# A change to a kernel

A Trainium2 kernel in raw Bass. Each change is traced through the code before it is run; then its result is given, and at the end why.

## The inputs

From the reference program:

~~~python
kernel_name = 'mk_rec_standalone_d1_rec_r8_06926e'
_drawn_inputs = setup_inputs
def setup_inputs(seed: int=0):
    np.random.seed(seed)
    _w = jnp.asarray
    def _rec_inputs():
        import jax
        import jax.numpy as jnp
        _rk = jax.random.key(seed)
        r_inputs = -0.000292821 + 1.00034 * jax.random.normal(jax.random.fold_in(_rk, 1), (1024, 32, 64), jnp.float32)
        return r_inputs
    r_inputs = _rec_inputs()
    def _L0_rec_setup():
        import jax, jax.numpy as jnp
        import numpy as np
        B, F_SIZE, DIM = (256, 32, 64)
        LAYER_SIZES = (128, 128)
        def _cin_forward(inputs, Ws, bs):
            batch, _, dim = inputs.shape
            x0 = inputs
            h = inputs
            finals = []
            n_layers = len(Ws)
            for i in range(n_layers):
                H = h.shape[1]
                M = x0.shape[1]
                z = jnp.einsum('bhd,bmd->bhmd', h, x0).reshape(batch, H * M, dim)
                out = jnp.einsum('bcd,oc->bod', z, Ws[i]) + bs[i][None, :, None]
                out = jax.nn.relu(out)
                size = Ws[i].shape[0]
                if i != n_layers - 1:
                    h = out[:, :size // 2, :]
                    finals.append(out[:, size // 2:, :])
                else:
                    finals.append(out)
            result = jnp.concatenate(finals, axis=1)
            return jnp.sum(result, axis=-1)
        key = jax.random.key(seed)
        k1, k2, k3 = jax.random.split(key, 3)
        inputs = jax.random.normal(k1, (B, F_SIZE, DIM), dtype=jnp.float32)
        W0 = jax.random.normal(k2, (128, F_SIZE * F_SIZE), dtype=jnp.float32) * 0.03
        b0 = jnp.zeros((128,), dtype=jnp.float32)
        W1 = jax.random.normal(k3, (128, 64 * F_SIZE), dtype=jnp.float32) * 0.03
        b1 = jnp.zeros((128,), dtype=jnp.float32)
        return {'inputs': inputs, 'W0': W0, 'b0': b0, 'W1': W1, 'b1': b1}
    _L0_rec_all = _L0_rec_setup()
    _L0_rec_in = {k: v for k, v in _L0_rec_all.items() if k in ('W0', 'b0', 'W1', 'b1')}
    del _L0_rec_all
    return {'r_inputs': r_inputs, 'L0_rec_W0': _L0_rec_in['W0'], 'L0_rec_b0': _L0_rec_in['b0'], 'L0_rec_W1': _L0_rec_in['W1'], 'L0_rec_b1': _L0_rec_in['b1']}
def setup_inputs(seed=0):
    import zlib
    import numpy as np
    out = dict(_drawn_inputs(seed))
    spreads = {'L0_rec_b0': (0.0, 0.1), 'L0_rec_b1': (0.0, 0.1)}
    factors = {}
    for name, (base, spread) in spreads.items():
        noise = np.random.default_rng([zlib.crc32(name.encode()), seed]).standard_normal(out[name].shape)
        drawn = base * np.exp(spread * noise) if base else spread * noise
        out[name] = jnp.asarray(drawn.astype(out[name].dtype))
    for name, factor in factors.items():
        out[name] = (out[name] * factor).astype(out[name].dtype)
    return out
~~~

## The kernel

This version passes the check below.

~~~python
from contextlib import ExitStack
import concourse.bass as bass
from concourse import mybir
F32 = mybir.dt.float32
F32R = mybir.dt.float32r
ALU = mybir.AluOpType
ACT = mybir.ActivationFunctionType
AX_X = mybir.AxisListType.X
P = 128
N = 512
H = 64
DIM = 64
BPC = N // DIM
BODY = 4
LEAD = 3
RING = 4
GPC = 5
SPLIT1 = 3
SPLIT0 = 1
assert LEAD < BODY and (BODY * GPC) % RING == 0
PAIRS = 40
COPY1, COPY2, COPY3 = [(0, 0, 40)], [(40, 0, 24), (104, 24, 16)], [(64, 0, 40)]
def past(count, n):
    return not isinstance(count, int) or count >= n
def build(nc, fields, spread, w0, w0swap, w1, takes, b0, b1, outT):
    S = fields.shape[1]
    CHUNKS = S // N
    BATCH = S // DIM
    assert CHUNKS % BODY == 0
    with ExitStack() as ctx:
        def sb(name, shape, dt=F32):
            return ctx.enter_context(nc.sbuf_tensor(name, shape, dt))
        def ps(name, shape):
            return ctx.enter_context(nc.psum_tensor(name, shape, F32))
        def sem(name):
            return ctx.enter_context(nc.semaphore(name))
        qv = sb("qv", [P, BODY, 5, N])
        au = sb("au", [P, 2, 2, N])
        z = sb("z", [P, RING, 4, N])
        zh = sb("zh", [P, RING, SPLIT1, N], F32R)
        zl = sb("zl", [P, RING, SPLIT1, N], F32R)
        pair_h = sb("pair_h", [P, 2, N], F32R)
        pair_l = sb("pair_l", [P, N], F32R)
        h = sb("h", [H, 2, N])
        p_sb = sb("p_sb", [P, 2, 4, N])
        r1 = sb("r1", [P, N])
        staged_w1 = p_sb[:, 1].rearrange("p i n -> p (i n)").rearrange("p (s o) -> p s o", o=P)
        staged = z[:, RING - 1].rearrange("p s n -> p (s n)").rearrange("p (s o) -> p s o", o=P)
        staged_w0, staged_w0swap = staged[:, 0:5], staged[:, 5:10]
        w0f = sb("w0f", [P, 5, P])
        w0h = sb("w0h", [P, 5, P], F32R)
        w0l = sb("w0l", [P, 5, P], F32R)
        wuv_low = sb("wuv_low", [P, P])
        wuv = sb("wuv", [P, P], F32R)
        w1f = sb("w1f", [P, 4, P])
        w1h = sb("w1h", [P, 16, P], F32R)
        w1l = sb("w1l", [P, 16, P], F32R)
        takes_sb = sb("takes_sb", [P, 2])
        b0_sb = sb("b0_sb", [P, 1])
        b1_sb = sb("b1_sb", [P, 1])
        sum0 = sb("sum0", [P, BATCH + BODY * BPC])
        sum1 = sb("sum1", [P, BATCH])
        p_ps = ps("p_ps", [P, 4, N])
        au_ps = ps("au_ps", [P, 2, N])
        out0 = ps("out0", [P, N])
        out1 = ps("out1", [P, N])
        w0_loaded = sem("w0_loaded")
        w1_loaded = sem("w1_loaded")
        qv_loaded = [sem(f"qv_loaded{s}") for s in range(BODY)]
        au_loaded = [sem(f"au_loaded{s}") for s in range(BODY)]
        w0f_ready = sem("w0f_ready")
        w0h_ready = sem("w0h_ready")
        w0l_ready = sem("w0l_ready")
        w1h_ready = sem("w1h_ready")
        w1l_ready = sem("w1l_ready")
        au_ready = sem("au_ready")
        z_ready = sem("z_ready")
        zh_ready = sem("zh_ready")
        zl1_ready = sem("zl1_ready")
        zl0_ready = sem("zl0_ready")
        pair_ready = sem("pair_ready")
        pair_h_ready = sem("pair_h_ready")
        pair_l_ready = sem("pair_l_ready")
        group_done = sem("group_done")
        layer0_done = sem("layer0_done")
        h_ready = sem("h_ready")
        p_spread = [sem(f"p_spread{s}") for s in range(2)]
        p_ready = sem("p_ready")
        r1_ready = sem("r1_ready")
        sum0_ready = sem("sum0_ready")
        sum1_ready = sem("sum1_ready")
        stored = sem("stored")
        block = ctx.enter_context(nc.Block())
        def is_last(c, n=1):
            return isinstance(c, int) and c >= CHUNKS - n
        def leads(c):
            return LEAD + (min(c, CHUNKS - LEAD) if isinstance(c, int) else c)
        def group1(c, j):
            return 4 * c + leads(c) + j
        def slot1(c, k, j):
            return (group1(c, j) if isinstance(c, int) else k * GPC + LEAD + j) % RING
        def group0(c):
            return c if isinstance(c, int) and c < LEAD else c * GPC + 4 - 4 * LEAD
        def slot0(c, k):
            return (group0(c) if isinstance(c, int) else k * GPC + 4 - 4 * LEAD) % RING
        def run(eng, chunk):
            for k in range(BODY):
                chunk(k, k)
            with eng.Fori(BODY, CHUNKS - BODY, BODY) as base:
                for k in range(BODY):
                    chunk(base + k, k)
            for k in range(BODY):
                chunk(CHUNKS - BODY + k, k)
        def next_(k, n=1):
            return (k + n) % BODY
        @block.sync
        def _(sp):
            def load_au(c, k):
                if past(c, 2):
                    sp.wait_ge(au_ready, c - 1)
                sp.dma_start(au[:, k % 2], spread[0:2, :, bass.ds(c * N, N)].rearrange("a p n -> p a n")).then_inc(au_loaded[k], 16)
            def load_qv(c, k):
                if past(c, BODY):
                    sp.wait_ge(z_ready, (c - BODY) * GPC + LEAD + 4)
                sp.dma_start(qv[:, k, 0:4], bass.AP(fields.tensor, c * N, [[0, 16], [4 * S, 8], [S, 4], [1, N]])).then_inc(qv_loaded[k], 16)
                sp.dma_start(qv[:, k, 4], spread[2, :, bass.ds(c * N, N)]).then_inc(qv_loaded[k], 16)
            def spread_h(c, k):
                sp.wait_ge(h_ready, c + 1)
                for i in range(4):
                    sp.dma_start(p_sb[:, k % 2, i], h[i:H:4, k % 2].unsqueeze(1).to_broadcast([H // 4, 8, N])).then_inc(p_spread[k % 2], 16)
            def chunk(c, k):
                if not past(c, LEAD):
                    load_qv(c, k)
                if not is_last(c):
                    load_au(c + 1, next_(k))
                if isinstance(c, int) and c == 3:
                    sp.wait_ge(w1l_ready, 1)
                if past(c, 2):
                    spread_h(c - 2, next_(k, -2))
                if past(c, LEAD):
                    load_qv(c, k)
            sp.dma_start(staged_w0, w0).then_inc(w0_loaded, 16)
            sp.dma_start(staged_w0swap, w0swap).then_inc(w0_loaded, 16)
            load_au(0, 0)
            run(sp, chunk)
            spread_h(CHUNKS - 2, BODY - 2)
            spread_h(CHUNKS - 1, BODY - 1)
            sp.wait_ge(sum0_ready, CHUNKS)
            sp.wait_ge(sum1_ready, CHUNKS)
            sp.dma_start(outT[0:64, :], sum0[H:P, 0:BATCH]).then_inc(stored, 16)
            sp.dma_start(outT[64:192, :], sum1[:, :]).then_inc(stored, 16)
            sp.wait_ge(stored, 32)
        @block.scalar
        def _(act):
            act.dma_start(takes_sb[:], takes).then_inc(w0_loaded, 16)
            act.dma_start(b0_sb[:], b0).then_inc(w0_loaded, 16)
            def fetch(c, k):
                act.wait_ge(au_loaded[k], 16 * (c // BODY + 1))
                if past(c, 1):
                    act.wait_ge(pair_l_ready, 2 * c)
                nc.scalar.activation(au_ps[:], au[:, k % 2], ACT.Copy).then_inc(au_ready, 1)
            def high(group, slot, split):
                act.wait_ge(z_ready, group + 1)
                nc.scalar.activation(zh[:, slot, 0:split], z[:, slot, 0:split], ACT.Copy).then_inc(zh_ready, 1)
            def high1(c, k, i):
                high(group1(c, i), slot1(c, k, i), SPLIT1)
            def high0(c, k):
                high(group0(c), slot0(c, k), SPLIT0)
            def high_pair(c):
                act.wait_ge(pair_ready, c + 1)
                if past(c, 1):
                    act.wait_ge(layer0_done, c)
                nc.scalar.activation(pair_h[:], au_ps[:], ACT.Copy).then_inc(pair_h_ready, 1)
            def relu_h(c, k):
                act.wait_ge(layer0_done, c + 1)
                nc.scalar.activation(h[:, k % 2], out0[0:H], ACT.Relu, bias=b0_sb[0:H]).then_inc(h_ready, 1)
            def fetch_p(c, k, half):
                if half == 0:
                    act.wait_ge(p_spread[k % 2], 4 * 16 * (c // 2 + 1))
                if past(c, 1):
                    act.wait_ge(z_ready, group1(c - 1, 2 * half + 1) + 1)
                some = slice(2 * half, 2 * half + 2)
                nc.scalar.activation(p_ps[:, some], p_sb[:, k % 2, some], ACT.Copy).then_inc(p_ready, 1)
            def sums0(c):
                for b in range(BPC):
                    row = out0[H:P, b * DIM:(b + 1) * DIM]
                    last = nc.scalar.activation(row, row, ACT.Relu, bias=b0_sb[H:P],
                                                accum_out=sum0[H:P, bass.ds(c * BPC + b, 1)])
                last.then_inc(sum0_ready, 1)
            def relu1(c):
                act.wait_ge(group_done, group1(c, 3) + 1)
                if past(c, 1):
                    act.wait_ge(sum1_ready, c)
                nc.scalar.activation(r1[:], out1[:], ACT.Relu, bias=b1_sb[:]).then_inc(r1_ready, 1)
            fetch(0, 0)
            act.wait_ge(w0f_ready, 1)
            nc.scalar.activation(w0h[:], w0f[:], ACT.Copy).then_inc(w0h_ready, 1)
            high0(0, 0)
            high_pair(0)
            fetch(1, 1)
            high0(1, 1)
            relu_h(0, 0)
            high_pair(1)
            sums0(0)
            fetch(2, 2)
            high0(2, 2)
            act.wait_ge(w1_loaded, 3 * 16)
            nc.scalar.activation(w1h[:], staged_w1, ACT.Copy).then_inc(w1h_ready, 1)
            relu_h(1, 1)
            sums0(1)
            high_pair(2)
            fetch_p(0, 0, 0)
            fetch_p(0, 0, 1)
            def chunk(c, k):
                high1(c, k, 0)
                if not is_last(c, LEAD):
                    fetch(c + LEAD, next_(k, LEAD))
                if past(c, 1):
                    relu1(c - 1)
                high1(c, k, 1)
                if not is_last(c, 2):
                    relu_h(c + 2, next_(k, 2))
                if not is_last(c):
                    fetch_p(c + 1, next_(k), 0)
                high1(c, k, 2)
                high1(c, k, 3)
                if not is_last(c, 2):
                    sums0(c + 2)
                if not is_last(c, LEAD):
                    high0(c + LEAD, next_(k, LEAD))
                    high_pair(c + LEAD)
                if not is_last(c):
                    fetch_p(c + 1, next_(k), 1)
            run(act, chunk)
            relu1(CHUNKS - 1)
        @block.gpsimd
        def _(pool):
            pool.wait_ge(qv_loaded[0], 2 * 16)
            for dst, src in ((staged_w1, w1), (b1_sb[:], b1), (w1f[:], w1.rearrange("p (i j) o -> p i j o", i=4)[:, :, 3])):
                pool.dma_start(dst, src).then_inc(w1_loaded, 16)
            def chunk(c, k):
                for i in range(4):
                    slot = slot1(c, k, i)
                    pool.wait_ge(zh_ready, group1(c, i) + 1)
                    nc.gpsimd.tensor_tensor(zl[:, slot], z[:, slot, 0:SPLIT1], zh[:, slot].bitcast(F32), ALU.subtract).then_inc(zl1_ready, 1)
            run(pool, chunk)
        @block.vector
        def _(dve):
            def products0(c, k):
                slot = slot0(c, k)
                dve.wait_ge(qv_loaded[k], 2 * 16 * (c // BODY + 1))
                dve.wait_ge(au_ready, c + 1)
                if past(c, LEAD):
                    dve.wait_ge(group_done, group0(c) - RING + 1)
                nc.vector.tensor_tensor(z[:, slot, 0:3], au_ps[:, 0].unsqueeze(1).to_broadcast([P, 3, N]), qv[:, k, 0:3], ALU.mult).then_inc(z_ready, 1)
            def products_pair(c, k):
                dve.wait_ge(z_ready, group0(c) + 1)
                nc.vector.tensor_tensor(au_ps[:], au_ps[:], qv[:, k, 3:5], ALU.mult).then_inc(pair_ready, 1)
            def products1(c, k, i):
                slot = slot1(c, k, i)
                if i % 2 == 0:
                    dve.wait_ge(p_ready, 2 * c + i // 2 + 1)
                if past(group1(c, i), RING):
                    dve.wait_ge(group_done, group1(c, i) - RING + 1)
                nc.vector.tensor_tensor(z[:, slot], p_ps[:, i].unsqueeze(1).to_broadcast([P, 4, N]), qv[:, k, 0:4], ALU.mult).then_inc(z_ready, 1)
            def low0(c, k):
                slot = slot0(c, k)
                dve.wait_ge(zh_ready, group0(c) + 1)
                nc.vector.tensor_tensor(zl[:, slot, 0:SPLIT0], z[:, slot, 0:SPLIT0], zh[:, slot, 0:SPLIT0].bitcast(F32), ALU.subtract).then_inc(zl0_ready, 1)
            def low_pair(c):
                dve.wait_ge(pair_h_ready, c + 1)
                nc.vector.tensor_tensor(pair_h[64:64 + PAIRS, 1], au_ps[64:64 + PAIRS, 1], pair_h[64:64 + PAIRS, 1].bitcast(F32), ALU.subtract).then_inc(pair_l_ready, 1)
                nc.vector.tensor_tensor(pair_l[:], au_ps[:, 0], pair_h[:, 0].bitcast(F32), ALU.subtract).then_inc(pair_l_ready, 1)
            def sums1(c):
                dve.wait_ge(r1_ready, c + 1)
                nc.vector.tensor_reduce(sum1[:, bass.ds(c * BPC, BPC)], r1[:].rearrange("p (b d) -> p b d", d=DIM), AX_X, ALU.add).then_inc(sum1_ready, 1)
            dve.wait_ge(w0_loaded, 4 * 16)
            nc.vector.tensor_tensor(w0f[:], staged_w0, staged_w0swap, ALU.add).then_inc(w0f_ready, 1)
            dve.wait_ge(w0h_ready, 1)
            nc.vector.tensor_tensor(w0l[:], w0f[:], w0h[:].bitcast(F32), ALU.subtract).then_inc(w0l_ready, 1)
            dve.wait_ge(w0l_ready, 1)
            nc.vector.tensor_scalar(wuv_low[:], w0l[:, 4].bitcast(F32), takes_sb[:, 1:2], None, ALU.mult).then_inc(w0l_ready, 1)
            dve.wait_ge(w0l_ready, 2)
            nc.vector.scalar_tensor_tensor(wuv[:], w0h[:, 4].bitcast(F32), takes_sb[:, 0:1], wuv_low[:], ALU.mult, ALU.add).then_inc(w0l_ready, 1)
            products0(0, 0)
            products_pair(0, 0)
            low0(0, 0)
            low_pair(0)
            products0(1, 1)
            products_pair(1, 1)
            low0(1, 1)
            low_pair(1)
            products0(2, 2)
            products_pair(2, 2)
            dve.wait_ge(w1h_ready, 1)
            nc.vector.tensor_tensor(w1l[:], staged_w1, w1h[:].bitcast(F32), ALU.subtract).then_inc(w1l_ready, 1)
            low0(2, 2)
            low_pair(2)
            def chunk(c, k):
                products1(c, k, 0)
                if past(c, 1) and not is_last(c, 2):
                    low0(c + 2, next_(k, 2))
                    low_pair(c + 2)
                products1(c, k, 1)
                products1(c, k, 2)
                products1(c, k, 3)
                if past(c, 1):
                    sums1(c - 1)
                if not is_last(c, LEAD):
                    products0(c + LEAD, next_(k, LEAD))
                    products_pair(c + LEAD, next_(k, LEAD))
            run(dve, chunk)
            sums1(CHUNKS - 1)
        @block.tensor
        def _(pe):
            def contract1(c, k, i):
                slot = slot1(c, k, i)
                if i == 0 and past(c, 1):
                    pe.wait_ge(r1_ready, c)
                pe.wait_ge(zh_ready, group1(c, i) + 1)
                for j in range(SPLIT1):
                    nc.tensor.matmul(out1[:], w1h[:, 4 * i + j], zh[:, slot, j], start=i == 0 and j == 0, stop=False)
                    nc.tensor.matmul(out1[:], w1l[:, 4 * i + j], zh[:, slot, j], start=False, stop=False)
                nc.tensor.matmul(out1[:], w1f[:, i], z[:, slot, 3], start=False, stop=False)
                pe.wait_ge(zl1_ready, 4 * c + i + 1)
                for j in range(SPLIT1):
                    last = nc.tensor.matmul(out1[:], w1h[:, 4 * i + j], zl[:, slot, j], start=False, stop=i == 3 and j == SPLIT1 - 1)
                last.then_inc(group_done, 1)
            def contract0(c, k):
                slot = slot0(c, k)
                if past(c, 1):
                    pe.wait_ge(h_ready, c)
                    pe.wait_ge(sum0_ready, c)
                pe.wait_ge(zh_ready, group0(c) + 1)
                for j in range(SPLIT0):
                    nc.tensor.matmul(out0[:], w0h[:, j], zh[:, slot, j], start=j == 0, stop=False)
                    nc.tensor.matmul(out0[:], w0l[:, j], zh[:, slot, j], start=False, stop=False)
                for j in range(SPLIT0, 3):
                    nc.tensor.matmul(out0[:], w0f[:, j], z[:, slot, j], start=False, stop=False)
                pe.wait_ge(pair_h_ready, c + 1)
                nc.tensor.matmul(out0[:], w0h[:, 3], pair_h[:, 0], start=False, stop=False)
                nc.tensor.matmul(out0[:], w0l[:, 3], pair_h[:, 0], start=False, stop=False)
                pe.wait_ge(zl0_ready, c + 1)
                for j in range(SPLIT0):
                    last = nc.tensor.matmul(out0[:], w0h[:, j], zl[:, slot, j], start=False, stop=False)
                last.then_inc(group_done, 1)
                pe.wait_ge(pair_l_ready, 2 * (c + 1))
                nc.tensor.matmul(out0[:], w0h[:, 3], pair_l[:], start=False, stop=False)
                nc.tensor.matmul(out0[:], wuv[:], pair_h[:, 1], start=False, stop=True).then_inc(layer0_done, 1)
            pe.wait_ge(w0h_ready, 1)
            pe.wait_ge(w0l_ready, 3)
            for c in range(LEAD):
                contract0(c, c)
            pe.wait_ge(w1_loaded, 3 * 16)
            pe.wait_ge(w1h_ready, 1)
            pe.wait_ge(w1l_ready, 1)
            def chunk(c, k):
                for i in range(4):
                    contract1(c, k, i)
                if not is_last(c, LEAD):
                    contract0(c + LEAD, next_(k, LEAD))
            run(pe, chunk)
def kernel(r_inputs, L0_rec_W0, L0_rec_b0, L0_rec_W1, L0_rec_b1):
    import numpy as np
    import concourse.bacc as bacc
    from concourse.bass_utils import run_bass_kernel_spmd
    x = np.asarray(r_inputs)
    B, M, D = x.shape
    fields = np.ascontiguousarray(np.transpose(x, (1, 0, 2))).reshape(M, B * D)
    pairs = np.array([(4 * k + i, 4 * k + j) for k in range(4) for i in range(4) for j in range(i, 4)])
    s, i, mb = (t.reshape(-1) for t in np.meshgrid(np.arange(4), np.arange(4), np.arange(8), indexing="ij"))
    block = np.where(s < 3, (mb + s + 1) % 8, 4 + mb % 4)
    fa = (4 * block + i)[:, None]
    fq = 4 * mb[:, None] + np.arange(4)[None, :]
    w0t = np.concatenate([np.asarray(L0_rec_W0).T, np.zeros((1, 128), np.float32)], axis=0)
    uv = np.zeros((P, 2), int)
    rows = np.full((P, 5), 1024)
    swapped = np.full((P, 5), 1024)
    rows[:, 0:4] = fa * 32 + fq
    swapped[:, 0:4] = np.where(block[:, None] != mb[:, None], fq * 32 + fa, 1024)
    takes = np.zeros((P, 2), np.float32)
    for part, copy in ((0, COPY1), (1, COPY2), (0, COPY3)):
        for first, pair, n in copy:
            u, v = pairs[pair:pair + n, 0], pairs[pair:pair + n, 1]
            uv[first:first + n] = pairs[pair:pair + n]
            rows[first:first + n, 4] = u * 32 + v
            swapped[first:first + n, 4] = np.where(u != v, v * 32 + u, 1024)
            takes[first:first + n, part] = 1
    w1 = np.asarray(L0_rec_W1).reshape(128, 16, 4, 8, 4).transpose(1, 3, 2, 4, 0).reshape(128, 16, 128)
    spread = fields[np.stack([fa[:, 0], uv[:, 0], uv[:, 1]])]
    arrays = {"fields": fields, "spread": spread, "w0": w0t[rows], "w0swap": w0t[swapped], "w1": w1, "takes": takes,
              "b0": np.asarray(L0_rec_b0).reshape(128, 1), "b1": np.asarray(L0_rec_b1).reshape(128, 1)}
    arrays = {name: np.ascontiguousarray(a) for name, a in arrays.items()}
    nc = bacc.Bacc("TRN2", target_bir_lowering=False, num_devices=1)
    args = [nc.dram_tensor(name, a.shape, mybir.dt.from_np(a.dtype), kind="ExternalInput").ap() for name, a in arrays.items()]
    outT = nc.dram_tensor("outT", (192, B), F32, kind="ExternalOutput").ap()
    build(nc, *args, outT)
    res = run_bass_kernel_spmd(nc, [arrays], core_ids=[0])
    return np.ascontiguousarray(res.results[0]["outT"].T)
~~~

## The check

Each version is built for the chip and then run in the instruction-level simulator with its race detector on. The run must end, and the outputs must be finite and agree with the reference within bounds. A version can fail by a data race, a semaphore race, a deadlock, NaN or inf, wrong values, a read of memory that it has not written, or a refusal by the build. The simulator fills memory that was never written with NaN and refuses most reads of bytes that still belong to an earlier tile. The race detector takes semaphore waits and drains, with what follows from them, as order. Queue order serves between TensorE's matmuls and transposes, except in the row-tile case below; on another engine it does not order a compute instruction's write after an earlier compute instruction's read, whatever the distance. It also counts as data races, when nothing orders them, two engines on one PSUM bank and 32-partition quadrant, reads included; two matmuls from different row tiles of one tiling mode into one bank and quadrant; and two Pool instructions in which different Q7 cores both read or both write the same 16 partitions, the cores being counted from each operand's start partition. A wait on an engine's compute instruction covers its earlier compute instructions. Most reads of SBUF or PSUM bytes last written under another tensor's name are refused, padding included.

## Change 1, to the kernel above

~~~diff
--- before.py
+++ after.py
@@ -218,14 +218,13 @@
                 if past(c, 1):
                     relu1(c - 1)
                 high1(c, k, 1)
+                if not is_last(c):
+                    fetch_p(c + 1, next_(k), 0)
                 if not is_last(c, 2):
                     relu_h(c + 2, next_(k, 2))
-                if not is_last(c):
-                    fetch_p(c + 1, next_(k), 0)
+                    sums0(c + 2)
                 high1(c, k, 2)
                 high1(c, k, 3)
-                if not is_last(c, 2):
-                    sums0(c + 2)
                 if not is_last(c, LEAD):
                     high0(c + LEAD, next_(k, LEAD))
                     high_pair(c + LEAD)
~~~

### Trace

1. The one hunk is in the ScalarE `chunk`.
 - (a) `fetch_p(c + 1, next_(k), 0)` moves ahead of `relu_h(c + 2, ...)`. It touches `p_sb`, `p_ps` banks 0 and 1, `p_spread`, `z_ready` and `p_ready`.
 - (b) `sums0(c + 2)` moves from after `high1(c, k, 3)` to just after `relu_h(c + 2)`. It touches `out0[H:P]`, `sum0` and `sum0_ready`. Its `is_last(c, 2)` guard is unchanged.
 - No shape or index changes.

2. New ScalarE order for c: high1 0, fetch(c+3), relu1(c-1), high1 1, fetch_p(c+1, 0), relu_h(c+2), sums0(c+2), high1 2, high1 3, high0(c+3), high_pair(c+3), fetch_p(c+1, 1). With S = 1024*64 = 65536, CHUNKS = 128.

3. Can fetch_p(c+1, 0) wait on something that relu_h(c+2) now supplies too late? It waits `p_spread[k % 2]`, filled by `spread_h(c+1)`, which waits `h_ready, c + 2`. That count comes from relu_h(c+1): for c=0 the prologue's relu_h(1), for c=5 chunk 4.
 - SP reaches spread_h(c+1) in its chunk c+3. Before it stands `load_au(c+4)`, needing `au_ready` c+3, which is fetch(c+2) in ScalarE chunk c-1, or the prologue.
 - The earlier `load_qv(c+2)` needs `z_ready` (c-2)*5+7 = 5c-3, already met by group1(c-2, 3) = 5c-4.
 - At c=0 SP also waits `w1l_ready`, which needs only the prologue's w1h. No cycle here.

4. Are `p_ps` banks 0 and 1 free at the earlier place? `act.wait_ge(z_ready, group1(c - 1, 2 * half + 1) + 1)`, called with c+1 and half 0, waits for products1(c, 1), at count 5c+5. high1(c, 1) just before already waits for that count. VectorE may still read banks 2 and 3, which are different banks. The wait itself orders the write after the reads.

5. Is relu_h(c+2) still safe on `h` slot c%2? Its earlier reader is spread_h(c). fetch_p(c, 0), in chunk c-1 or the prologue, waited for all 64 increments of that group, 64*(c//2+1). The DMA page of the Trainium skill says that only the full count shows every engine's data landed, and 4*16 is the full count of four DMAs. The next group on that semaphore, spread_h(c+2), waits for `h_ready` c+3 from this relu_h, so it cannot mix into the earlier wait.

6. Does spread_h(c+2) overwrite `p_sb` slot c%2 too early? Its `h_ready` c+3 comes from relu_h(c+2), behind both halves of fetch_p(c) in chunk c-1. A wait on a compute instruction of ScalarE covers its earlier compute instructions. For c=0 those are the two prologue calls. The move leaves both in front.

7. Does sums0(c+2) read finished sums? It has no wait. relu_h(c+2), now directly before it, has `act.wait_ge(layer0_done, c + 1)` called with c+2, so count c+3, incremented by the last matmul of contract0(c+2). That wait governs both, including at c=0 and c=125.
 - In-place writes of `out0[H:P]` touch partitions 64-127. relu_h reads 0-63, so no write follows its read of the same bytes.
 - The previous sums0(c+1) on those bytes is ordered through `pe.wait_ge(sum0_ready, c)` in contract0(c+2), then layer0_done.

8. Can PE meet ScalarE in the `out0` bank? contract0(c+3) waits `h_ready` c+3 and `sum0_ready` c+3 before its first matmul, so both moved readers have ended. The other PE writes are to `out1`, another bank. The PSUM page of the Trainium skill makes bank and quadrant the unit of collision, and VectorE never touches `out0`.

9. Can the relu_h wait before high1 2 deadlock? It already stood there. contract0(c+2) sits in PE chunk c-1 and needs zh and pair_h of c+2, made in ScalarE chunk c-1, plus low0 and low_pair(c+2), placed on VectorE after products1(c, 0).
 - products1(c, 0) needs `p_ready` 2c+1 from chunk c-1 and `group_done` 5c.
 - PE's contract1(c-1) needs no high1 of chunk c.
 - Earlier sums0 adds no wait, and sum0_ready only rises sooner.

10. Do counting semaphores keep their meaning? `p_ready` still receives half 0 then half 1; `zh_ready` keeps the order of groups 5c+3..5c+6, then group0(c+3) = 5c+7. `h_ready` and `sum0_ready` rise once per c.

11. Last trips: c=126 runs fetch_p(127, 0) without relu_h or sums0, as before. c=127 runs neither. sums0(127) falls in c=125, so SP's final `sum0_ready, CHUNKS` is met.

12. Weighing: no fault follows from the steps. The riskiest access is sums0's earlier in-place write of `out0[H:P]`, closed by `act.wait_ge(layer0_done, c + 1)` in front and `pe.wait_ge(sum0_ready, c)` behind. The forecast is a pass.

Verdict before the run: it passes the check (chance of passing: 96 in 100).

### Result

The version passed the check.

## Why change 1 passed

A near version failed with a data race:

~~~text
PsumBankConflict: PSUM bank conflict (core 0): Activation READ(out0) and the earlier PE WRITE(out0) both use PSUM bank 6, partitions 64-95, and nothing orders them: the earlier instruction is PE instruction #27 and engine Activation is only synchronized with PE instructions through #25.
Prior Instruction I-1671 :  PE Matmult out=[dt.float32@out0_set:[[512, 128], [1, 512]]] in=[dt.float32r@pair_h_set+512:[[1024, 128], [1, 512]], dt.float32r@wuv_set:[[128, 128], [1, 128]]] start_tensor_calc=False stop_tensor_calc=True tile_size=(128, 128) tile_position=(0, 0)  update:S[layer0_done]++1
[cut]
~~~

From that version to this one:

~~~diff
--- before.py
+++ after.py
@@ -221,9 +221,9 @@
                 if not is_last(c):
                     fetch_p(c + 1, next_(k), 0)
+                if not is_last(c, 2):
+                    relu_h(c + 2, next_(k, 2))
+                    sums0(c + 2)
                 high1(c, k, 2)
                 high1(c, k, 3)
-                if not is_last(c, 2):
-                    sums0(c + 2)
-                    relu_h(c + 2, next_(k, 2))
                 if not is_last(c, LEAD):
                     high0(c + LEAD, next_(k, LEAD))
~~~

`sums0` has no wait of its own. It rewrites `out0[H:P]` in place, in the bank that `contract0` fills on TensorE. In the passing order `relu_h(c + 2, ...)` runs directly before it on ScalarE, and its `act.wait_ge(layer0_done, c + 1)`, called with c+2, asks for count c+3. The last matmul of `contract0(c + 2)` raises that count, so the one wait covers both readers. Behind them, `pe.wait_ge(h_ready, c)` and `pe.wait_ge(sum0_ready, c)` hold back the next `contract0`.

The near version issues `sums0(c + 2)` before `relu_h(c + 2, ...)`, so the read of `out0` comes ahead of the wait. Its message shows this: an Activation read of `out0`, partitions 64-95, against the matmul that carries `layer0_done` (I-1671, `wuv_set` with `pair_h_set`), with ScalarE synchronized only through PE #25 while the writer is #27. Partitions from 64 up are the `out0[H:P]` of `sums0`. The rule comes from the code's wait and from the bank-and-quadrant collision that the message and the PSUM page of the Trainium skill both state.

On a chip. No chip run of this version is shown, and a pass in the simulator leaves that open.

The trace in hindsight. The forecast was right. Step 7 decided it: it found that `sums0` has no wait and that the preceding `relu_h` wait, count c+3, governs it. Step 8 closed the other direction through `contract0(c + 3)`, which waits for both counts at c+3. Recounted: CHUNKS is 65536/512 = 128; `group1(c, 1)` + 1 is 5c+5 up to c=125, and 634, which is 5c+4, at c=126, because `leads` stops growing there; `group0(c+3)` is 5c+7; `load_qv(c+2)` waits for 5(c-2)+7 = 5c-3. The closed forms in steps 4 and 10, 5c+5 and 5c+3..5c+6, are too high past c=125; the waits for these counts use `group1` itself, so nothing turns on it. The pass settles, for the checker, the deadlock questions of steps 3 and 9 and the `p_ps`, `h` and `p_sb` reuse of steps 4 to 6.

To carry over. When a call without its own wait is moved on an engine's queue, find the earlier call whose semaphore wait covers it and check that this call still comes first. Here `sums0` relies on the `layer0_done` wait in `relu_h`.
